# A change to a kernel

A Trainium2 kernel in raw Bass. Each change is traced through the code before it is run; then its result is given, and at the end why.

## The inputs

The reference program's inputs, by name, type and shape:

~~~text
x: float32 [32, 32, 512]
condB_coeff: float32 [32]
itok_B_0_15: int32 [32]
mask_Bx4096x4096_ik1: int32 [32, 512, 512]
L0_cond_W: float32 [512, 512]
L0_cond_b: float32 [512]
L1_cond_weights: float32 [16, 32, 32]
~~~

## The kernel

This version passes the check below.

~~~python
from contextlib import ExitStack
import concourse.bass as bass
from concourse import mybir
F32 = mybir.dt.float32
I32 = mybir.dt.int32
ALU = mybir.AluOpType
ACT = mybir.ActivationFunctionType
AX_X = mybir.AxisListType.X
P = 128
def cond_resid_kernel(
    nc: bass.Bass,
    x: bass.AP,
    coeff: bass.AP,
    cond: bass.AP,
    mask: bass.AP,
    W: bass.AP,
    bias: bass.AP,
    weights: bass.AP,
    out: bass.AP,
):
    B, S, D = x.shape
    NCOND, C, _ = weights.shape
    T = D // P
    BG = P // S
    G = B // BG
    SLOTS = 2 * BG
    MIX_FREE = 1
    LAST = G - 1
    HALF = D // 2
    GAP = P // NCOND
    assert S == C == 32 and T == BG == 4 and G % 2 == 0 and B * S == 2 * T * P and 2 * NCOND == C
    x_v = x.rearrange("b s d -> (b s) d").rearrange("(n p r) d -> n p (r d)", n=2, r=T)
    out_v = out.rearrange("(g b) s d -> g (b s) d", b=BG)
    mask_v = mask.rearrange("b (p t) o -> b p (t o)", p=P)
    w_v = W.rearrange("(p q) i -> p q i", q=T)
    cw_v = weights.rearrange("n c d -> n (c d)")
    with ExitStack() as ctx:
        def sb(name, shape, dt=F32):
            return ctx.enter_context(nc.sbuf_tensor(name, shape, dt))
        def pb(name, shape):
            return ctx.enter_context(nc.psum_tensor(name, shape, F32))
        def sem(name):
            return ctx.enter_context(nc.semaphore(name))
        raw = sb("raw", [P, SLOTS, T * D], I32)
        sgn = sb("sgn", [P, BG, T * D])
        x_in = sb("x_in", [P, 2, T * D])
        xT = sb("xT", [P, T, B * S])
        x1 = sb("x1", [P, BG, D])
        y = sb("y", [P, G, D])
        w_in = y[:, 0:T, :]
        cw = y[:, T:T + C * C // D, :].rearrange("n a e -> n (a e)")
        wT = sb("wT", [P, T * D])
        w2 = sb("w2", [P, B, C])
        w2r = sb("w2r", [P, G, BG * C])
        x_now = sb("x_now", [P, BG, T * S])
        w2_now = sb("w2_now", [P, BG * C])
        ident = sb("ident", [P, P])
        ident_c = sb("ident_c", [P, C])
        kq = sb("kq", [P, 1])
        ones = sb("ones", [C, P])
        row = sb("row", [1, 2 * B])
        cond_row = sb("cond_row", [1, B], I32)
        wrap = sb("wrap", [1, 2 * B])
        bias_row = sb("bias_row", [1, D])
        bias_all = sb("bias_all", [P, D])
        twice_c = sb("twice_c", [P, B])
        minus_c = sb("minus_c", [P, B])
        onehot = sb("onehot", [P, T, B])
        acc = [pb(f"acc{n}", [P, D]) for n in range(BG)]
        mix = pb("mix", [P, D])
        spare = pb("spare", [P, D])
        gat = [pb(f"gat{n}", [P, D]) for n in range(2)]
        xtr = [[spare, acc[0], acc[1], acc[2]], [acc[3], spare, acc[0], acc[1]]]
        half_landed = [sem(f"half_landed{n}") for n in range(2)]
        mask_landed = [sem(f"mask_landed{n}") for n in range(SLOTS)]
        w_landed = sem("w_landed")
        x_landed = [sem(f"x_landed{n}") for n in range(2)]
        small_landed = sem("small_landed")
        cw_zero = sem("cw_zero")
        cw_landed = sem("cw_landed")
        ident_zero = sem("ident_zero")
        ident_ready = sem("ident_ready")
        kq_ready = sem("kq_ready")
        ones_ready = sem("ones_ready")
        table_step = sem("table_step")
        row_ready = sem("row_ready")
        bc_done = sem("bc_done")
        bias_done = sem("bias_done")
        bias_ready = sem("bias_ready")
        coeff_ready = sem("coeff_ready")
        onehot_ready = sem("onehot_ready")
        gather_done = sem("gather_done")
        w2_turned = sem("w2_turned")
        w2_ready = sem("w2_ready")
        staged = sem("staged")
        staged_w2 = sem("staged_w2")
        wT_done = sem("wT_done")
        wT_act = sem("wT_act")
        wT_dve = sem("wT_dve")
        xtr_done = sem("xtr_done")
        xT_act = sem("xT_act")
        xT_dve = sem("xT_dve")
        signs = sem("signs")
        acc_done = sem("acc_done")
        x1_ready = sem("x1_ready")
        mix_done = sem("mix_done")
        y_ready = sem("y_ready")
        stored = sem("stored")
        last_stored = sem("last_stored")
        block = ctx.enter_context(nc.Block())
        @block.sync
        def _(sp):
            def load_mask(b):
                if b >= SLOTS:
                    sp.wait_ge(signs, 2 * (b - SLOTS) + 2)
                sp.dma_start(raw[:, b % SLOTS, :], mask_v[b, :, :]).then_inc(mask_landed[b % SLOTS], 16)
            def store(g):
                sp.wait_ge(y_ready, MIX_FREE + g + 1)
                sp.dma_start(out_v[g, :, :], y[:, g, :]).then_inc(stored, 16)
            sp.dma_start(w_in, w_v).then_inc(w_landed, 16)
            sp.dma_start(x_in[:, 0, :], x_v[0, :, :]).then_inc(x_landed[0], 16)
            sp.dma_start(x_in[:, 1, :], x_v[1, :, :]).then_inc(x_landed[1], 16)
            for b in range(B - 1):
                load_mask(b)
            sp.wait_ge(signs, 2 * (B - 1 - SLOTS) + 2)
            for n in range(2):
                lo = 2 * D * n
                sp.dma_start(raw[:, SLOTS - 1, lo:lo + 2 * D], mask_v[B - 1, :, lo:lo + 2 * D])\
                    .then_inc(half_landed[n], 16)
            for g in range(LAST):
                store(g)
            sp.wait_ge(y_ready, MIX_FREE + LAST + 1)
            sp.dma_start(out_v[LAST, 0:P - S, :], y[0:P - S, LAST, :]).then_inc(last_stored, 16)
            sp.wait_ge(y_ready, MIX_FREE + LAST + 2)
            sp.dma_start(out_v[LAST, P - S:P, 0:HALF], y[P - S:P, LAST, 0:HALF]).then_inc(last_stored, 16)
            sp.wait_ge(last_stored, 48)
            sp.wait_ge(stored, 16 * LAST)
        @block.gpsimd
        def _(pool):
            nc.gpsimd.memset(ident[:, :], 0.0).then_inc(ident_zero, 1)
            pool.wait_ge(ident_zero, 1)
            nc.gpsimd.affine_select(out=ident[:, :], in_=ident[:, :], compare_op=ALU.not_equal, fill=1.0,
                                    base=0, pattern=[[-1, P]], channel_multiplier=1).then_inc(ident_ready, 1)
            nc.gpsimd.iota(kq[:, :], [[0, 1]], base=0, channel_multiplier=1,
                           allow_small_or_imprecise_dtypes=True).then_inc(kq_ready, 1)
            pool.wait_ge(table_step, 1)
            pool.wait_ge(w2_turned, 2)
            nc.gpsimd.tensor_tensor(
                w2r[:, :, :].rearrange("p g (b d) -> p g b d", b=BG),
                w2[:, :, :].rearrange("p (g b) d -> p g b d", b=BG),
                ident_c[:, :].unsqueeze(1).unsqueeze(1).to_broadcast([P, G, BG, C]),
                ALU.add).then_inc(w2_ready, 1)
        @block.scalar
        def _(act):
            act.dma_start(cond_row[:, :], cond.unsqueeze(0)).then_inc(small_landed, 16)
            act.dma_start(row[:, B:2 * B], coeff.unsqueeze(0)).then_inc(small_landed, 16)
            act.dma_start(bias_row[:, :], bias.unsqueeze(0)).then_inc(small_landed, 16)
            act.wait_ge(cw_zero, 1)
            act.dma_start(cw[0:P:GAP, :], cw_v).then_inc(cw_landed, 16)
            for t in range(0, T, 2):
                act.wait_ge(wT_done, t + 1)
                nc.scalar.activation(wT[:, D * t:D * t + D], acc[t][:, :], ACT.Copy).then_inc(wT_act, 1)
            def copy_x(n, t):
                act.wait_ge(xtr_done, T * n + t + 1)
                nc.scalar.activation(xT[:, t, D * n:D * n + D], xtr[n][t][:, :], ACT.Copy).then_inc(xT_act, 1)
            for n in range(2):
                copy_x(n, 0)
                copy_x(n, 2)
            act.wait_ge(bias_done, 1)
            nc.scalar.activation(bias_all[:, :], mix[:, :], ACT.Copy).then_inc(bias_ready, 1)
            def stage(b):
                nc.scalar.activation(x_now[:, b % BG, :].rearrange("p (t s) -> p t s", t=T),
                                     xT[:, :, S * b:S * b + S], ACT.Copy).then_inc(staged, 1)
            def evacuate(b):
                g, j = b // BG, b % BG
                act.wait_ge(acc_done, b + 1)
                if j == 0 and g > 0:
                    act.wait_ge(mix_done, g)
                nc.scalar.activation(x1[:, j, :], acc[j][:, :], ACT.Copy).then_inc(x1_ready, 1)
            act.wait_ge(xT_act, 4)
            act.wait_ge(xT_dve, 4)
            for b in range(BG):
                stage(b)
            for b in range(B - 1):
                evacuate(b)
                if b + BG < B:
                    stage(b + BG)
                if b % BG == 0:
                    act.wait_ge(w2_ready, 1)
                    nc.scalar.activation(w2_now[:, :], w2r[:, b // BG, :], ACT.Copy).then_inc(staged_w2, 1)
            act.wait_ge(acc_done, B)
            for lo in (0, HALF):
                nc.scalar.activation(x1[:, BG - 1, lo:lo + HALF], acc[3][:, lo:lo + HALF], ACT.Copy)\
                    .then_inc(x1_ready, 1)
            act.wait_ge(y_ready, MIX_FREE + LAST + 3)
            act.dma_start(out_v[LAST, P - S:P, HALF:D], y[P - S:P, LAST, HALF:D]).then_inc(last_stored, 16)
        @block.vector
        def _(dve):
            nc.vector.nop().then_inc(y_ready, MIX_FREE)
            nc.vector.memset(ones[:, :], 1.0).then_inc(ones_ready, 1)
            nc.vector.memset(cw, 0.0).then_inc(cw_zero, 1)
            dve.wait_ge(ident_ready, 1)
            nc.vector.tensor_reduce(ident_c[:, :], ident[:, :].rearrange("p (k c) -> p c k", c=C),
                                    AX_X, ALU.add).then_inc(table_step, 1)
            dve.wait_ge(small_landed, 48)
            nc.vector.tensor_scalar(wrap[:, 0:B], cond_row[:, :], 0.0, float(NCOND), ALU.is_lt, ALU.mult)\
                .then_inc(table_step, 1)
            dve.wait_ge(table_step, 2)
            nc.vector.tensor_tensor(wrap[:, B:2 * B], cond_row[:, :], wrap[:, 0:B], ALU.add)\
                .then_inc(table_step, 1)
            dve.wait_ge(table_step, 3)
            nc.vector.tensor_scalar(row[:, 0:B], wrap[:, B:2 * B], 0.0, float(NCOND - 1), ALU.max, ALU.min)\
                .then_inc(row_ready, 1)
            def copy_w(t):
                dve.wait_ge(wT_done, t + 1)
                nc.vector.tensor_copy(wT[:, D * t:D * t + D], acc[t][:, :]).then_inc(wT_dve, 1)
            copy_w(1)
            dve.wait_ge(bc_done, 1)
            dve.wait_ge(kq_ready, 1)
            nc.vector.tensor_scalar(onehot[:, :, :], mix[:, 0:B].unsqueeze(1).to_broadcast([P, T, B]),
                                    float(GAP), kq[:, 0:1], ALU.mult, ALU.is_equal).then_inc(onehot_ready, 1)
            nc.vector.tensor_scalar(twice_c[:, :], mix[:, B:2 * B], 2.0, None, ALU.mult).then_inc(coeff_ready, 1)
            nc.vector.tensor_scalar(minus_c[:, :], mix[:, B:2 * B], -1.0, None, ALU.mult).then_inc(coeff_ready, 1)
            copy_w(3)
            def copy_x(n, t):
                dve.wait_ge(xtr_done, T * n + t + 1)
                nc.vector.tensor_copy(xT[:, t, D * n:D * n + D], xtr[n][t][:, :]).then_inc(xT_dve, 1)
            def convert(b):
                dve.wait_ge(mask_landed[b % SLOTS], 16 * (b // SLOTS) + 16)
                if b >= BG:
                    dve.wait_ge(acc_done, b - BG + 1)
                nc.vector.tensor_scalar(sgn[:, b % BG, :], raw[:, b % SLOTS, :], twice_c[:, b:b + 1],
                                        minus_c[:, b:b + 1], ALU.mult, ALU.add).then_inc(signs, 2)
            def convert_half(n):
                lo = 2 * D * n
                dve.wait_ge(half_landed[n], 16)
                dve.wait_ge(acc_done, B - BG)
                nc.vector.tensor_scalar(sgn[:, BG - 1, lo:lo + 2 * D], raw[:, SLOTS - 1, lo:lo + 2 * D],
                                        twice_c[:, B - 1:B], minus_c[:, B - 1:B], ALU.mult, ALU.add)\
                    .then_inc(signs, 1)
            def turn_weights(n):
                dve.wait_ge(gather_done, 1)
                nc.vector.transpose(
                    w2[:, :, n * NCOND:n * NCOND + NCOND].rearrange("p b d -> p d b"),
                    gat[n][:, :].rearrange("p (d c) -> p d c", c=C)).then_inc(w2_turned, 1)
            def finish(g, bank, p0, p1, lo, hi):
                nc.vector.scalar_tensor_tensor(y[p0:p1, g, lo:hi], bias_all[p0:p1, lo:hi],
                                               gat[0][p0:p1, 0:1], bank, ALU.mult, ALU.add).then_inc(y_ready, 1)
            copy_x(0, 1)
            copy_x(0, 3)
            turn_weights(0)
            turn_weights(1)
            copy_x(1, 1)
            copy_x(1, 3)
            dve.wait_ge(coeff_ready, 2)
            for b in range(BG + 1):
                convert(b)
            dve.wait_ge(bias_ready, 1)
            for g in range(LAST):
                convert(BG * g + BG + 1)
                dve.wait_ge(mix_done, g + 1)
                finish(g, mix[:, :], 0, P, 0, D)
                convert(BG * g + BG + 2)
                if g < LAST - 1:
                    convert(BG * g + BG + 3)
                    convert(BG * g + BG + 4)
            convert_half(0)
            convert_half(1)
            dve.wait_ge(mix_done, G)
            finish(LAST, mix[0:P - S, :], 0, P - S, 0, D)
            dve.wait_ge(mix_done, G + 1)
            finish(LAST, acc[0][P - S:P, 0:HALF], P - S, P, 0, HALF)
            dve.wait_ge(mix_done, G + 2)
            finish(LAST, acc[1][P - S:P, 0:HALF], P - S, P, HALF, D)
        @block.tensor
        def _(pe):
            def linear(g, j):
                pe.wait_ge(staged, BG * g + j + 1)
                for t in range(T):
                    nc.tensor.matmul(acc[j][S * t:S * t + S, :], x_now[:, j, S * t:S * t + S],
                                     wT[:, D * t:D * t + D], start=True, stop=False)
            def signed(g, j, half):
                pe.wait_ge(signs, 2 * BG * g + 2 * j + 1 + half)
                for t in range(2 * half, 2 * half + 2):
                    last = nc.tensor.matmul(acc[j][S * t:S * t + S, :], x_now[:, j, S * t:S * t + S],
                                            sgn[:, j, D * t:D * t + D], start=False, stop=True)
                return last
            def sample(g, j):
                linear(g, j)
                signed(g, j, 0)
                signed(g, j, 1).then_inc(acc_done, 1)
            def second(bank, j, lo, w):
                return nc.tensor.matmul(bank[S * j:S * j + S, 0:w], w2_now[:, C * j:C * j + C],
                                        x1[:, j, lo:lo + w], start=True, stop=True)
            def column_sums():
                nc.tensor.matmul(gat[0][:, 0:1], w2_now[0:C, :], ones[0:C, 0:1], start=True, stop=True)
            def transpose_w(t):
                for q in range(T):
                    to = acc[t][:, :].rearrange("p (a q) -> p q a", q=T)[:, q, :]
                    block_w = w_in[:, q, :].rearrange("p (a t) -> p t a", t=T)[:, t, :]
                    if q == t:
                        nc.tensor.matmul(to, block_w, ident[:, :], start=True, stop=False)
                        last = nc.tensor.matmul(to, ident[:, :], ident[:, :], start=False, stop=True)
                    else:
                        last = nc.tensor.transpose(to, block_w, ident[:, :])
                last.then_inc(wT_done, 1)
            def transpose_x(n, t):
                for r in range(T):
                    last = nc.tensor.transpose(xtr[n][t][:, :].rearrange("p (i r) -> p r i", r=T)[:, r, :],
                                               x_in[:, n, D * r:D * r + D].rearrange("p (a t) -> p t a", t=T)[:, t, :],
                                               ident[:, :])
                last.then_inc(xtr_done, 1)
            pe.wait_ge(ident_ready, 1)
            pe.wait_ge(w_landed, 16)
            transpose_w(0)
            transpose_w(1)
            pe.wait_ge(ones_ready, 1)
            pe.wait_ge(row_ready, 1)
            nc.tensor.matmul(mix[:, 0:2 * B], ones[0:1, :], row[:, :], start=True, stop=True).then_inc(bc_done, 1)
            transpose_w(2)
            transpose_w(3)
            pe.wait_ge(x_landed[0], 16)
            transpose_x(0, 0)
            pe.wait_ge(wT_act, 1)
            transpose_x(0, 1)
            pe.wait_ge(wT_dve, 1)
            transpose_x(0, 2)
            pe.wait_ge(wT_act, 2)
            transpose_x(0, 3)
            pe.wait_ge(onehot_ready, 1)
            pe.wait_ge(cw_landed, 16)
            for n in range(2):
                last = nc.tensor.matmul(
                    gat[n][:, :], onehot[:, :, :].rearrange("n t b -> n (t b)"),
                    cw.rearrange("n (c d) -> n d c", c=C)[:, n * NCOND:n * NCOND + NCOND, :],
                    start=True, stop=True)
            last.then_inc(gather_done, 1)
            pe.wait_ge(x_landed[1], 16)
            pe.wait_ge(wT_dve, 2)
            transpose_x(1, 0)
            pe.wait_ge(xT_act, 1)
            transpose_x(1, 1)
            pe.wait_ge(xT_dve, 1)
            transpose_x(1, 2)
            pe.wait_ge(xT_act, 2)
            transpose_x(1, 3)
            pe.wait_ge(coeff_ready, 2)
            nc.tensor.matmul(mix[:, :], ones[0:1, :], bias_row[:, :], start=True, stop=True).then_inc(bias_done, 1)
            for j in range(BG - 1):
                sample(0, j)
            pe.wait_ge(w2_turned, 2)
            with pe.Fori(0, LAST) as g:
                sample(g, BG - 1)
                sample(g + 1, 0)
                pe.wait_ge(staged_w2, g + 1)
                pe.wait_ge(x1_ready, BG * g + BG)
                pe.wait_ge(y_ready, MIX_FREE + g)
                column_sums()
                for j in range(BG):
                    last = second(mix, j, 0, D)
                last.then_inc(mix_done, 1)
                for j in range(1, BG - 1):
                    sample(g + 1, j)
            linear(LAST, BG - 1)
            pe.wait_ge(staged_w2, G)
            pe.wait_ge(y_ready, MIX_FREE + LAST)
            column_sums()
            pe.wait_ge(x1_ready, B - 2)
            for j in range(BG - 2):
                second(mix, j, 0, D)
            signed(LAST, BG - 1, 0)
            pe.wait_ge(x1_ready, B - 1)
            second(mix, BG - 2, 0, D).then_inc(mix_done, 1)
            signed(LAST, BG - 1, 1).then_inc(acc_done, 1)
            for n, (bank, lo) in enumerate([(acc[0], 0), (acc[1], HALF)]):
                pe.wait_ge(x1_ready, B + n)
                second(bank, BG - 1, lo, HALF).then_inc(mix_done, 1)
_INS = ["x", "condB_coeff", "itok_B_0_15", "mask_Bx4096x4096_ik1", "L0_cond_W", "L0_cond_b", "L1_cond_weights"]
def kernel(**inputs):
    import numpy as _np
    import concourse.bacc as _bacc
    from concourse import mybir as _mybir
    from concourse.bass_utils import run_bass_kernel_spmd as _run
    nc = _bacc.Bacc("TRN2", target_bir_lowering=False, num_devices=1)
    arrays, args = {}, []
    for name in _INS:
        a = _np.ascontiguousarray(inputs[name])
        arrays[f"in_{name}_dram"] = a
        args.append(nc.dram_tensor(f"in_{name}_dram", a.shape, _mybir.dt.from_np(a.dtype), kind="ExternalInput").ap())
    out = nc.dram_tensor("out_dram", inputs["x"].shape, _mybir.dt.float32, kind="ExternalOutput").ap()
    cond_resid_kernel(nc, *args, out)
    r = _run(nc, [arrays], core_ids=[0])
    return r.results[0]["out_dram"]
~~~

## The check

Each version is built for the chip and then run in the instruction-level simulator with its race detector on. The run must end, and the outputs must be finite and agree with the reference within bounds. A version can fail by a data race, a semaphore race, a deadlock, NaN or inf, wrong values, a read of memory that it has not written, or a refusal by the build. The simulator fills memory that was never written with NaN and refuses most reads of bytes that still belong to an earlier tile.

## Change 1, to the kernel above

~~~diff
--- before.py
+++ after.py
@@ -24,10 +24,10 @@
     BG = P // S
     G = B // BG
     SLOTS = 2 * BG
-    MIX_FREE = 1
     LAST = G - 1
-    HALF = D // 2
     GAP = P // NCOND
+    STEP = T * SLOTS
+    GROUP = STEP // 2
     assert S == C == 32 and T == BG == 4 and G % 2 == 0 and B * S == 2 * T * P and 2 * NCOND == C
     x_v = x.rearrange("b s d -> (b s) d").rearrange("(n p r) d -> n p (r d)", n=2, r=T)
     out_v = out.rearrange("(g b) s d -> g (b s) d", b=BG)
@@ -42,20 +42,19 @@
         def sem(name):
             return ctx.enter_context(nc.semaphore(name))
         raw = sb("raw", [P, SLOTS, T * D], I32)
-        sgn = sb("sgn", [P, BG, T * D])
-        x_in = sb("x_in", [P, 2, T * D])
+        sgn = sb("sgn", [P, SLOTS, T * D])
+        x_in = sgn[:, SLOTS - 2:SLOTS, :]
+        ones_w = sgn[:, 0, :]
         xT = sb("xT", [P, T, B * S])
-        x1 = sb("x1", [P, BG, D])
+        x1 = sb("x1", [P, SLOTS, D])
+        w_in = x1[:, 0:T, :]
+        cw = x1[:, T:T + C * C // D, :].rearrange("n a e -> n (a e)")
         y = sb("y", [P, G, D])
-        w_in = y[:, 0:T, :]
-        cw = y[:, T:T + C * C // D, :].rearrange("n a e -> n (a e)")
-        wT = sb("wT", [P, T * D])
+        wT = sb("wT", [P, T, D])
         w2 = sb("w2", [P, B, C])
-        w2r = sb("w2r", [P, G, BG * C])
-        x_now = sb("x_now", [P, BG, T * S])
-        w2_now = sb("w2_now", [P, BG * C])
+        x_now = sb("x_now", [P, 2, T, P])
+        w2_now = sb("w2_now", [P, 2, BG * C])
         ident = sb("ident", [P, P])
-        ident_c = sb("ident_c", [P, C])
         kq = sb("kq", [P, 1])
         ones = sb("ones", [C, P])
         row = sb("row", [1, 2 * B])
@@ -66,20 +65,21 @@
         twice_c = sb("twice_c", [P, B])
         minus_c = sb("minus_c", [P, B])
         onehot = sb("onehot", [P, T, B])
-        acc = [pb(f"acc{n}", [P, D]) for n in range(BG)]
-        mix = pb("mix", [P, D])
-        spare = pb("spare", [P, D])
-        gat = [pb(f"gat{n}", [P, D]) for n in range(2)]
-        xtr = [[spare, acc[0], acc[1], acc[2]], [acc[3], spare, acc[0], acc[1]]]
+        acc = pb("acc", [P, BG, D])
+        mix = pb("mix", [P, 2, D])
+        gat = pb("gat", [P, 2, D])
+        mask_landed = [sem(f"mask_landed{n}") for n in range(SLOTS)]
         half_landed = [sem(f"half_landed{n}") for n in range(2)]
-        mask_landed = [sem(f"mask_landed{n}") for n in range(SLOTS)]
         w_landed = sem("w_landed")
         x_landed = [sem(f"x_landed{n}") for n in range(2)]
         small_landed = sem("small_landed")
         cw_zero = sem("cw_zero")
         cw_landed = sem("cw_landed")
+        cw_ready = sem("cw_ready")
         ident_zero = sem("ident_zero")
         ident_ready = sem("ident_ready")
+        ones_w_zero = sem("ones_w_zero")
+        ones_w_ready = sem("ones_w_ready")
         kq_ready = sem("kq_ready")
         ones_ready = sem("ones_ready")
         table_step = sem("table_step")
@@ -91,15 +91,12 @@
         onehot_ready = sem("onehot_ready")
         gather_done = sem("gather_done")
         w2_turned = sem("w2_turned")
-        w2_ready = sem("w2_ready")
-        staged = sem("staged")
-        staged_w2 = sem("staged_w2")
         wT_done = sem("wT_done")
-        wT_act = sem("wT_act")
-        wT_dve = sem("wT_dve")
+        wT_ready = sem("wT_ready")
         xtr_done = sem("xtr_done")
         xT_act = sem("xT_act")
         xT_dve = sem("xT_dve")
+        staged = sem("staged")
         signs = sem("signs")
         acc_done = sem("acc_done")
         x1_ready = sem("x1_ready")
@@ -110,30 +107,26 @@
         block = ctx.enter_context(nc.Block())
         @block.sync
         def _(sp):
-            def load_mask(b):
+            sp.dma_start(w_in, w_v).then_inc(w_landed, 16)
+            for n in range(2):
+                sp.dma_start(x_in[:, n, :], x_v[n, :, :]).then_inc(x_landed[n], 16)
+            for b in range(B - 1):
                 if b >= SLOTS:
-                    sp.wait_ge(signs, 2 * (b - SLOTS) + 2)
+                    sp.wait_ge(acc_done, b - SLOTS + 1)
                 sp.dma_start(raw[:, b % SLOTS, :], mask_v[b, :, :]).then_inc(mask_landed[b % SLOTS], 16)
-            def store(g):
-                sp.wait_ge(y_ready, MIX_FREE + g + 1)
-                sp.dma_start(out_v[g, :, :], y[:, g, :]).then_inc(stored, 16)
-            sp.dma_start(w_in, w_v).then_inc(w_landed, 16)
-            sp.dma_start(x_in[:, 0, :], x_v[0, :, :]).then_inc(x_landed[0], 16)
-            sp.dma_start(x_in[:, 1, :], x_v[1, :, :]).then_inc(x_landed[1], 16)
-            for b in range(B - 1):
-                load_mask(b)
-            sp.wait_ge(signs, 2 * (B - 1 - SLOTS) + 2)
+            sp.wait_ge(acc_done, B - SLOTS)
             for n in range(2):
                 lo = 2 * D * n
                 sp.dma_start(raw[:, SLOTS - 1, lo:lo + 2 * D], mask_v[B - 1, :, lo:lo + 2 * D])\
                     .then_inc(half_landed[n], 16)
             for g in range(LAST):
-                store(g)
-            sp.wait_ge(y_ready, MIX_FREE + LAST + 1)
+                sp.wait_ge(y_ready, STEP + GROUP * (g + 1))
+                sp.dma_start(out_v[g, :, :], y[:, g, :]).then_inc(stored, 16)
+            sp.wait_ge(y_ready, STEP + GROUP * G)
             sp.dma_start(out_v[LAST, 0:P - S, :], y[0:P - S, LAST, :]).then_inc(last_stored, 16)
-            sp.wait_ge(y_ready, MIX_FREE + LAST + 2)
-            sp.dma_start(out_v[LAST, P - S:P, 0:HALF], y[P - S:P, LAST, 0:HALF]).then_inc(last_stored, 16)
-            sp.wait_ge(last_stored, 48)
+            sp.wait_ge(y_ready, STEP + GROUP * (G + 1))
+            sp.dma_start(out_v[LAST, P - S:P, :], y[P - S:P, LAST, :]).then_inc(last_stored, 16)
+            sp.wait_ge(last_stored, 32)
             sp.wait_ge(stored, 16 * LAST)
         @block.gpsimd
         def _(pool):
@@ -141,15 +134,30 @@
             pool.wait_ge(ident_zero, 1)
             nc.gpsimd.affine_select(out=ident[:, :], in_=ident[:, :], compare_op=ALU.not_equal, fill=1.0,
                                     base=0, pattern=[[-1, P]], channel_multiplier=1).then_inc(ident_ready, 1)
+            nc.gpsimd.memset(ones_w, 0.0).then_inc(ones_w_zero, 1)
+            pool.wait_ge(ones_w_zero, 1)
+            ones_tp = ones_w.rearrange("p (t o) -> p t o", t=T)
+            nc.gpsimd.affine_select(out=ones_tp, in_=ones_tp, compare_op=ALU.not_equal, fill=1.0,
+                                    base=0, pattern=[[1, T], [-1, D]], channel_multiplier=T)\
+                .then_inc(ones_w_ready, 1)
             nc.gpsimd.iota(kq[:, :], [[0, 1]], base=0, channel_multiplier=1,
                            allow_small_or_imprecise_dtypes=True).then_inc(kq_ready, 1)
-            pool.wait_ge(table_step, 1)
-            pool.wait_ge(w2_turned, 2)
-            nc.gpsimd.tensor_tensor(
-                w2r[:, :, :].rearrange("p g (b d) -> p g b d", b=BG),
-                w2[:, :, :].rearrange("p (g b) d -> p g b d", b=BG),
-                ident_c[:, :].unsqueeze(1).unsqueeze(1).to_broadcast([P, G, BG, C]),
-                ALU.add).then_inc(w2_ready, 1)
+            pool.wait_ge(cw_landed, 16)
+            nc.gpsimd.tensor_scalar(cw[:, 0:C * C:C + 1], cw[:, 0:C * C:C + 1], 1.0, None, ALU.add)\
+                .then_inc(cw_ready, 1)
+            for g in range(G):
+                if g == 0:
+                    pool.wait_ge(xT_act, 2)
+                elif g == G // 2:
+                    pool.wait_ge(xT_act, 3)
+                    pool.wait_ge(xT_dve, 1)
+                if g >= 2:
+                    pool.wait_ge(mix_done, 2 * g - 2)
+                nc.gpsimd.tensor_copy(x_now[:, g % 2, :, :], xT[:, :, P * g:P * g + P]).then_inc(staged, GROUP // 2)
+                if g == 0:
+                    pool.wait_ge(w2_turned, 2)
+                nc.gpsimd.tensor_copy(w2_now[:, g % 2, :].rearrange("p (b d) -> p b d", b=BG),
+                                      w2[:, BG * g:BG * g + BG, :]).then_inc(staged, GROUP // 2)
         @block.scalar
         def _(act):
             act.dma_start(cond_row[:, :], cond.unsqueeze(0)).then_inc(small_landed, 16)
@@ -157,224 +165,160 @@
             act.dma_start(bias_row[:, :], bias.unsqueeze(0)).then_inc(small_landed, 16)
             act.wait_ge(cw_zero, 1)
             act.dma_start(cw[0:P:GAP, :], cw_v).then_inc(cw_landed, 16)
-            for t in range(0, T, 2):
-                act.wait_ge(wT_done, t + 1)
-                nc.scalar.activation(wT[:, D * t:D * t + D], acc[t][:, :], ACT.Copy).then_inc(wT_act, 1)
-            def copy_x(n, t):
-                act.wait_ge(xtr_done, T * n + t + 1)
-                nc.scalar.activation(xT[:, t, D * n:D * n + D], xtr[n][t][:, :], ACT.Copy).then_inc(xT_act, 1)
-            for n in range(2):
-                copy_x(n, 0)
-                copy_x(n, 2)
+            def copy_x(n, t, banks):
+                act.wait_ge(xtr_done, T * n + t + 2)
+                nc.scalar.activation(xT[:, t:t + 2, D * n:D * n + D], banks, ACT.Copy).then_inc(xT_act, 1)
+            copy_x(0, 0, mix[:, :, :])
+            copy_x(0, 2, gat[:, :, :])
+            copy_x(1, 0, acc[:, 0:2, :])
             act.wait_ge(bias_done, 1)
-            nc.scalar.activation(bias_all[:, :], mix[:, :], ACT.Copy).then_inc(bias_ready, 1)
-            def stage(b):
-                nc.scalar.activation(x_now[:, b % BG, :].rearrange("p (t s) -> p t s", t=T),
-                                     xT[:, :, S * b:S * b + S], ACT.Copy).then_inc(staged, 1)
+            nc.scalar.activation(bias_all[:, :], gat[:, 0, :], ACT.Copy).then_inc(bias_ready, 1)
             def evacuate(b):
-                g, j = b // BG, b % BG
                 act.wait_ge(acc_done, b + 1)
-                if j == 0 and g > 0:
-                    act.wait_ge(mix_done, g)
-                nc.scalar.activation(x1[:, j, :], acc[j][:, :], ACT.Copy).then_inc(x1_ready, 1)
-            act.wait_ge(xT_act, 4)
-            act.wait_ge(xT_dve, 4)
-            for b in range(BG):
-                stage(b)
-            for b in range(B - 1):
+                nc.scalar.activation(x1[:, b % SLOTS, :], acc[:, b % BG, :], ACT.Copy).then_inc(x1_ready, T)
+            def convert_slice(b, t):
+                lo = D * t
+                nc.scalar.activation(sgn[:, b % SLOTS, lo:lo + D], raw[:, b % SLOTS, lo:lo + D], ACT.Identity,
+                                     bias=minus_c[:, b:b + 1], scale=twice_c[:, b:b + 1]).then_inc(signs, 1)
+            for b in range(B - 3):
                 evacuate(b)
-                if b + BG < B:
-                    stage(b + BG)
-                if b % BG == 0:
-                    act.wait_ge(w2_ready, 1)
-                    nc.scalar.activation(w2_now[:, :], w2r[:, b // BG, :], ACT.Copy).then_inc(staged_w2, 1)
-            act.wait_ge(acc_done, B)
-            for lo in (0, HALF):
-                nc.scalar.activation(x1[:, BG - 1, lo:lo + HALF], acc[3][:, lo:lo + HALF], ACT.Copy)\
-                    .then_inc(x1_ready, 1)
-            act.wait_ge(y_ready, MIX_FREE + LAST + 3)
-            act.dma_start(out_v[LAST, P - S:P, HALF:D], y[P - S:P, LAST, HALF:D]).then_inc(last_stored, 16)
+            act.wait_ge(mask_landed[SLOTS - 2], 16 * (B // SLOTS))
+            convert_slice(B - 2, T - 1)
+            evacuate(B - 3)
+            act.wait_ge(half_landed[0], 16)
+            convert_slice(B - 1, 1)
+            evacuate(B - 2)
+            evacuate(B - 1)
         @block.vector
         def _(dve):
-            nc.vector.nop().then_inc(y_ready, MIX_FREE)
+            nc.vector.memset(cw, 0.0).then_inc(cw_zero, 1)
             nc.vector.memset(ones[:, :], 1.0).then_inc(ones_ready, 1)
-            nc.vector.memset(cw, 0.0).then_inc(cw_zero, 1)
-            dve.wait_ge(ident_ready, 1)
-            nc.vector.tensor_reduce(ident_c[:, :], ident[:, :].rearrange("p (k c) -> p c k", c=C),
-                                    AX_X, ALU.add).then_inc(table_step, 1)
+            dve.nop().then_inc(y_ready, STEP)
             dve.wait_ge(small_landed, 48)
             nc.vector.tensor_scalar(wrap[:, 0:B], cond_row[:, :], 0.0, float(NCOND), ALU.is_lt, ALU.mult)\
                 .then_inc(table_step, 1)
-            dve.wait_ge(table_step, 2)
+            dve.wait_ge(table_step, 1)
             nc.vector.tensor_tensor(wrap[:, B:2 * B], cond_row[:, :], wrap[:, 0:B], ALU.add)\
                 .then_inc(table_step, 1)
-            dve.wait_ge(table_step, 3)
+            dve.wait_ge(table_step, 2)
             nc.vector.tensor_scalar(row[:, 0:B], wrap[:, B:2 * B], 0.0, float(NCOND - 1), ALU.max, ALU.min)\
                 .then_inc(row_ready, 1)
-            def copy_w(t):
-                dve.wait_ge(wT_done, t + 1)
-                nc.vector.tensor_copy(wT[:, D * t:D * t + D], acc[t][:, :]).then_inc(wT_dve, 1)
-            copy_w(1)
             dve.wait_ge(bc_done, 1)
             dve.wait_ge(kq_ready, 1)
-            nc.vector.tensor_scalar(onehot[:, :, :], mix[:, 0:B].unsqueeze(1).to_broadcast([P, T, B]),
+            nc.vector.tensor_scalar(onehot[:, :, :], gat[:, 1, 0:B].unsqueeze(1).to_broadcast([P, T, B]),
                                     float(GAP), kq[:, 0:1], ALU.mult, ALU.is_equal).then_inc(onehot_ready, 1)
-            nc.vector.tensor_scalar(twice_c[:, :], mix[:, B:2 * B], 2.0, None, ALU.mult).then_inc(coeff_ready, 1)
-            nc.vector.tensor_scalar(minus_c[:, :], mix[:, B:2 * B], -1.0, None, ALU.mult).then_inc(coeff_ready, 1)
-            copy_w(3)
-            def copy_x(n, t):
-                dve.wait_ge(xtr_done, T * n + t + 1)
-                nc.vector.tensor_copy(xT[:, t, D * n:D * n + D], xtr[n][t][:, :]).then_inc(xT_dve, 1)
-            def convert(b):
-                dve.wait_ge(mask_landed[b % SLOTS], 16 * (b // SLOTS) + 16)
-                if b >= BG:
-                    dve.wait_ge(acc_done, b - BG + 1)
-                nc.vector.tensor_scalar(sgn[:, b % BG, :], raw[:, b % SLOTS, :], twice_c[:, b:b + 1],
-                                        minus_c[:, b:b + 1], ALU.mult, ALU.add).then_inc(signs, 2)
-            def convert_half(n):
-                lo = 2 * D * n
-                dve.wait_ge(half_landed[n], 16)
-                dve.wait_ge(acc_done, B - BG)
-                nc.vector.tensor_scalar(sgn[:, BG - 1, lo:lo + 2 * D], raw[:, SLOTS - 1, lo:lo + 2 * D],
-                                        twice_c[:, B - 1:B], minus_c[:, B - 1:B], ALU.mult, ALU.add)\
-                    .then_inc(signs, 1)
-            def turn_weights(n):
+            nc.vector.tensor_scalar(twice_c[:, :], gat[:, 1, B:2 * B], 2.0, None, ALU.mult).then_inc(coeff_ready, 1)
+            nc.vector.tensor_scalar(minus_c[:, :], gat[:, 1, B:2 * B], -1.0, None, ALU.mult).then_inc(coeff_ready, 1)
+            dve.wait_ge(ones_w_ready, 1)
+            for t in range(0, T, 2):
+                dve.wait_ge(wT_done, t + 2)
+                nc.vector.tensor_tensor(wT[:, t:t + 2, :], acc[:, t:t + 2, :],
+                                        ones_w.rearrange("p (t o) -> p t o", t=T)[:, t:t + 2, :], ALU.add)\
+                    .then_inc(wT_ready, 1)
+            dve.wait_ge(xtr_done, 2 * T)
+            nc.vector.tensor_copy(xT[:, 2:T, D:2 * D], acc[:, 2:T, :]).then_inc(xT_dve, 1)
+            for n in range(2):
                 dve.wait_ge(gather_done, 1)
                 nc.vector.transpose(
                     w2[:, :, n * NCOND:n * NCOND + NCOND].rearrange("p b d -> p d b"),
-                    gat[n][:, :].rearrange("p (d c) -> p d c", c=C)).then_inc(w2_turned, 1)
-            def finish(g, bank, p0, p1, lo, hi):
-                nc.vector.scalar_tensor_tensor(y[p0:p1, g, lo:hi], bias_all[p0:p1, lo:hi],
-                                               gat[0][p0:p1, 0:1], bank, ALU.mult, ALU.add).then_inc(y_ready, 1)
-            copy_x(0, 1)
-            copy_x(0, 3)
-            turn_weights(0)
-            turn_weights(1)
-            copy_x(1, 1)
-            copy_x(1, 3)
+                    mix[:, n, :].rearrange("p (d c) -> p d c", c=C)).then_inc(w2_turned, 1)
+            def convert(b, t0, t1):
+                lo, hi = D * t0, D * t1
+                nc.vector.tensor_scalar(sgn[:, b % SLOTS, lo:hi], raw[:, b % SLOTS, lo:hi], twice_c[:, b:b + 1],
+                                        minus_c[:, b:b + 1], ALU.mult, ALU.add).then_inc(signs, t1 - t0)
+            def finish(g, p0, p1):
+                nc.vector.scalar_tensor_tensor(y[p0:p1, g, :], bias_all[p0:p1, :], gat[p0:p1, g % 2, 0:1],
+                                               mix[p0:p1, g % 2, :], ALU.mult, ALU.add).then_inc(y_ready, GROUP)
             dve.wait_ge(coeff_ready, 2)
-            for b in range(BG + 1):
-                convert(b)
-            dve.wait_ge(bias_ready, 1)
-            for g in range(LAST):
-                convert(BG * g + BG + 1)
-                dve.wait_ge(mix_done, g + 1)
-                finish(g, mix[:, :], 0, P, 0, D)
-                convert(BG * g + BG + 2)
-                if g < LAST - 1:
-                    convert(BG * g + BG + 3)
-                    convert(BG * g + BG + 4)
-            convert_half(0)
-            convert_half(1)
-            dve.wait_ge(mix_done, G)
-            finish(LAST, mix[0:P - S, :], 0, P - S, 0, D)
-            dve.wait_ge(mix_done, G + 1)
-            finish(LAST, acc[0][P - S:P, 0:HALF], P - S, P, 0, HALF)
-            dve.wait_ge(mix_done, G + 2)
-            finish(LAST, acc[1][P - S:P, 0:HALF], P - S, P, HALF, D)
+            dve.wait_ge(wT_ready, 2)
+            for b in range(B - 1):
+                dve.wait_ge(mask_landed[b % SLOTS], 16 * (b // SLOTS) + 16)
+                convert(b, 0, T if b < B - 2 else T - 1)
+                if b == BG:
+                    dve.wait_ge(bias_ready, 1)
+                if b % BG == 0 and b > 0:
+                    dve.wait_ge(mix_done, 2 * (b // BG))
+                    finish(b // BG - 1, 0, P)
+            dve.wait_ge(half_landed[0], 16)
+            convert(B - 1, 0, 1)
+            dve.wait_ge(half_landed[1], 16)
+            convert(B - 1, 2, T)
+            dve.wait_ge(mix_done, 2 * G - 1)
+            finish(LAST, 0, P - S)
+            dve.wait_ge(mix_done, 2 * G)
+            finish(LAST, P - S, P)
         @block.tensor
         def _(pe):
-            def linear(g, j):
-                pe.wait_ge(staged, BG * g + j + 1)
-                for t in range(T):
-                    nc.tensor.matmul(acc[j][S * t:S * t + S, :], x_now[:, j, S * t:S * t + S],
-                                     wT[:, D * t:D * t + D], start=True, stop=False)
-            def signed(g, j, half):
-                pe.wait_ge(signs, 2 * BG * g + 2 * j + 1 + half)
-                for t in range(2 * half, 2 * half + 2):
-                    last = nc.tensor.matmul(acc[j][S * t:S * t + S, :], x_now[:, j, S * t:S * t + S],
-                                            sgn[:, j, D * t:D * t + D], start=False, stop=True)
-                return last
-            def sample(g, j):
-                linear(g, j)
-                signed(g, j, 0)
-                signed(g, j, 1).then_inc(acc_done, 1)
-            def second(bank, j, lo, w):
-                return nc.tensor.matmul(bank[S * j:S * j + S, 0:w], w2_now[:, C * j:C * j + C],
-                                        x1[:, j, lo:lo + w], start=True, stop=True)
-            def column_sums():
-                nc.tensor.matmul(gat[0][:, 0:1], w2_now[0:C, :], ones[0:C, 0:1], start=True, stop=True)
-            def transpose_w(t):
+            pe.wait_ge(ident_ready, 1)
+            pe.wait_ge(w_landed, 16)
+            for t in range(T):
                 for q in range(T):
-                    to = acc[t][:, :].rearrange("p (a q) -> p q a", q=T)[:, q, :]
-                    block_w = w_in[:, q, :].rearrange("p (a t) -> p t a", t=T)[:, t, :]
-                    if q == t:
-                        nc.tensor.matmul(to, block_w, ident[:, :], start=True, stop=False)
-                        last = nc.tensor.matmul(to, ident[:, :], ident[:, :], start=False, stop=True)
-                    else:
-                        last = nc.tensor.transpose(to, block_w, ident[:, :])
+                    last = nc.tensor.transpose(acc[:, t, :].rearrange("p (a q) -> p q a", q=T)[:, q, :],
+                                               w_in[:, q, :].rearrange("p (a t) -> p t a", t=T)[:, t, :],
+                                               ident[:, :])
                 last.then_inc(wT_done, 1)
-            def transpose_x(n, t):
+            pe.wait_ge(ones_ready, 1)
+            pe.wait_ge(row_ready, 1)
+            nc.tensor.matmul(gat[:, 1, 0:2 * B], ones[0:1, :], row[:, :], start=True, stop=True).then_inc(bc_done, 1)
+            def transpose_x(n, t, bank):
                 for r in range(T):
-                    last = nc.tensor.transpose(xtr[n][t][:, :].rearrange("p (i r) -> p r i", r=T)[:, r, :],
+                    last = nc.tensor.transpose(bank.rearrange("p (i r) -> p r i", r=T)[:, r, :],
                                                x_in[:, n, D * r:D * r + D].rearrange("p (a t) -> p t a", t=T)[:, t, :],
                                                ident[:, :])
                 last.then_inc(xtr_done, 1)
-            pe.wait_ge(ident_ready, 1)
-            pe.wait_ge(w_landed, 16)
-            transpose_w(0)
-            transpose_w(1)
-            pe.wait_ge(ones_ready, 1)
-            pe.wait_ge(row_ready, 1)
-            nc.tensor.matmul(mix[:, 0:2 * B], ones[0:1, :], row[:, :], start=True, stop=True).then_inc(bc_done, 1)
-            transpose_w(2)
-            transpose_w(3)
             pe.wait_ge(x_landed[0], 16)
-            transpose_x(0, 0)
-            pe.wait_ge(wT_act, 1)
-            transpose_x(0, 1)
-            pe.wait_ge(wT_dve, 1)
-            transpose_x(0, 2)
-            pe.wait_ge(wT_act, 2)
-            transpose_x(0, 3)
+            transpose_x(0, 0, mix[:, 0, :])
+            transpose_x(0, 1, mix[:, 1, :])
+            transpose_x(0, 2, gat[:, 0, :])
             pe.wait_ge(onehot_ready, 1)
-            pe.wait_ge(cw_landed, 16)
+            pe.wait_ge(coeff_ready, 2)
+            transpose_x(0, 3, gat[:, 1, :])
+            pe.wait_ge(x_landed[1], 16)
+            pe.wait_ge(wT_ready, 2)
+            for t in range(T):
+                transpose_x(1, t, acc[:, t, :])
+            pe.wait_ge(xT_act, 2)
+            nc.tensor.matmul(gat[:, 0, :], ones[0:1, :], bias_row[:, :], start=True, stop=True).then_inc(bias_done, 1)
+            pe.wait_ge(cw_ready, 1)
             for n in range(2):
                 last = nc.tensor.matmul(
-                    gat[n][:, :], onehot[:, :, :].rearrange("n t b -> n (t b)"),
+                    mix[:, n, :], onehot[:, :, :].rearrange("n t b -> n (t b)"),
                     cw.rearrange("n (c d) -> n d c", c=C)[:, n * NCOND:n * NCOND + NCOND, :],
                     start=True, stop=True)
             last.then_inc(gather_done, 1)
-            pe.wait_ge(x_landed[1], 16)
-            pe.wait_ge(wT_dve, 2)
-            transpose_x(1, 0)
-            pe.wait_ge(xT_act, 1)
-            transpose_x(1, 1)
+            def linear(g, j):
+                for t in range(T):
+                    nc.tensor.matmul(acc[S * t:S * t + S, j, :], x_now[:, g, t, S * j:S * j + S], wT[:, t, :],
+                                     start=True, stop=False)
+            def signed(g, j):
+                for t in range(T):
+                    last = nc.tensor.matmul(acc[S * t:S * t + S, j, :], x_now[:, g, t, S * j:S * j + S],
+                                            sgn[:, BG * g + j, D * t:D * t + D], start=False, stop=True)
+                last.then_inc(acc_done, 1)
+            def second(g, j):
+                return nc.tensor.matmul(mix[S * j:S * j + S, g, :], w2_now[:, g, C * j:C * j + C],
+                                        x1[:, BG * g + j, :], start=True, stop=True)
+            pe.wait_ge(xT_act, 3)
             pe.wait_ge(xT_dve, 1)
-            transpose_x(1, 2)
-            pe.wait_ge(xT_act, 2)
-            transpose_x(1, 3)
-            pe.wait_ge(coeff_ready, 2)
-            nc.tensor.matmul(mix[:, :], ones[0:1, :], bias_row[:, :], start=True, stop=True).then_inc(bias_done, 1)
-            for j in range(BG - 1):
-                sample(0, j)
-            pe.wait_ge(w2_turned, 2)
-            with pe.Fori(0, LAST) as g:
-                sample(g, BG - 1)
-                sample(g + 1, 0)
-                pe.wait_ge(staged_w2, g + 1)
-                pe.wait_ge(x1_ready, BG * g + BG)
-                pe.wait_ge(y_ready, MIX_FREE + g)
-                column_sums()
-                for j in range(BG):
-                    last = second(mix, j, 0, D)
-                last.then_inc(mix_done, 1)
-                for j in range(1, BG - 1):
-                    sample(g + 1, j)
-            linear(LAST, BG - 1)
-            pe.wait_ge(staged_w2, G)
-            pe.wait_ge(y_ready, MIX_FREE + LAST)
-            column_sums()
-            pe.wait_ge(x1_ready, B - 2)
-            for j in range(BG - 2):
-                second(mix, j, 0, D)
-            signed(LAST, BG - 1, 0)
-            pe.wait_ge(x1_ready, B - 1)
-            second(mix, BG - 2, 0, D).then_inc(mix_done, 1)
-            signed(LAST, BG - 1, 1).then_inc(acc_done, 1)
-            for n, (bank, lo) in enumerate([(acc[0], 0), (acc[1], HALF)]):
-                pe.wait_ge(x1_ready, B + n)
-                second(bank, BG - 1, lo, HALF).then_inc(mix_done, 1)
+            pe.wait_ge(bias_ready, 1)
+            with nc.Fori(0, STEP * (G // 2), STEP, engines=bass.OrderedEngineSet([pe.engine]),
+                         hint_back_edge=True) as turn:
+                for g in range(2):
+                    at = GROUP * g
+                    pe.wait_ge(staged, turn + (at + GROUP // 2))
+                    for j in range(BG):
+                        linear(g, j)
+                        pe.wait_ge(signs, turn + (at + T * j + T))
+                        signed(g, j)
+                    pe.wait_ge(staged, turn + (at + GROUP))
+                    pe.wait_ge(y_ready, turn + (at + GROUP))
+                    nc.tensor.matmul(gat[:, g, 0:1], w2_now[0:C, g, :], ones[0:C, 0:1], start=True, stop=True)
+                    pe.wait_ge(x1_ready, turn + (at + T * (BG - 1)))
+                    for j in range(BG - 1):
+                        last = second(g, j)
+                    last.then_inc(mix_done, 1)
+                    pe.wait_ge(x1_ready, turn + (at + GROUP))
+                    second(g, BG - 1).then_inc(mix_done, 1)
 _INS = ["x", "condB_coeff", "itok_B_0_15", "mask_Bx4096x4096_ik1", "L0_cond_W", "L0_cond_b", "L1_cond_weights"]
 def kernel(**inputs):
     import numpy as _np
~~~

### Trace

1. The diff, hunk by hunk.
   - Constants: `MIX_FREE` and `HALF` go; `STEP` and `GROUP` come.
   - SBUF: `sgn` and `x1` get 8 slots. `x_in` and `ones_w` alias `sgn`; `w_in` and `cw` alias `x1`. `x_now` and `w2_now` are double buffered; `w2r` and `ident_c` go.
   - PSUM: `acc` (4 banks), `mix` (2) and `gat` (2).
   - Semaphores: `cw_ready`, `ones_w_*` and `wT_ready` are new; several are removed.
   - SP: mask loads wait on `acc_done`, and store thresholds are rescaled.
   - Pool: builds `ones_w`, adds the diagonal to `cw`, and stages `x_now`/`w2_now`.
   - ACT: paired copies, evacuation, and two mask slices through `convert_slice`.
   - DVE: wT additions, `convert` with counts, `finish`.
   - PE: one loop over two groups per turn.

2. Sizes: S=32, P=128, D=512, B=32, G=8, SLOTS=8, STEP=32, GROUP=16. Large SBUF tensors in KiB: raw 64, sgn 64, xT 16, x1 16, y 16, wT 8, w2 4, x_now 4, w2_now 1, biases 4, and about 2.5 of small ones. That is near 199.5 against about 208, so it fits. PSUM is 4+2+2 = 8 banks exactly.

3. Does the `sgn` alias lose data? `ones_w` is slot 0. `convert(0)` comes after `wT_ready` 2, when both additions have read it. `x_in` is slots 6 and 7, and DVE waited `xtr_done` 8 before any convert, so all x transposes are over. Closed by `dve.wait_ge(xtr_done, 2 * T)`.

4. Does the `x1` alias lose data? `w_in` (slots 0-3) and `cw` (slots 4-5) are last read by PE before the first sample. ACT writes `x1` only after `acc_done` 1. The chain on `cw` is DVE memset, ACT DMA after `cw_zero`, Pool add after `cw_landed`, PE after `cw_ready`. The slice 0:1024:33 names 32 elements, c == d. Closed.

5. Are the identities right? `ones_w` is 1 where 4p+t-o = 0, and wT[p,t,o] is W[o,4p+t], so the addition lies on the diagonal. The onehot picks one `cw` row, whose diagonal now carries 1, replacing the `ident_c` addition. The DVE addition has one PSUM and one SBUF input, which is legal. Pool touches only SBUF.

6. Setup PSUM. The broadcast uses gat bank 1, and `transpose_x(0, 3, ...)` waits `onehot_ready` and `coeff_ready` 2 before rewriting it. The acc banks are rewritten after `wT_ready` 2. The bias matmul on gat bank 0 waits `xT_act` 2, which also frees mix for the gathers. The first samples wait `xT_act` 3 and `xT_dve` 1. Each reuse has its wait.

7. Loop counts for group k, with turn = 32*(k//2).
   - `staged` waits 16k+8 and 16k+16; Pool adds 8+8 per group.
   - `y_ready` waits 16k+16: 16 and 32 are met by the initial 32, and k=2 needs 48, which is finish(0). For k=7, 128 needs finish(5).
   - `x1_ready` waits 16k+12 and 16k+16, at 4 per evacuation. The end of each group thus frees all four acc banks for the next.
   - Pool g=2 waits `mix_done` 2, so group 0 has read `x_now[0]` and `w2_now[0]`.
   - Final stores need 32+128 = 160 and 176, which the finishes reach.
   No cycle appears.

8. Slot reuse. Mask b=8 waits `acc_done` 1, so `signed` of sample 0 is complete, and so is its conversion. `convert(8)` waits that DMA, which also frees sgn slot 0. At b=31 the halves wait `acc_done` 24, which is sample 23, the previous user of slot 7. For x1, `acc_done` b+1 follows the second matmuls of the earlier group in PE order; the Trainium skill's page "TensorE: Matmul & The Clock Gate" states that matmuls complete in program order. Closed.

9. Last `finish(LAST, 0, P - S)` reads mix bank 1 on partitions 0-95 while `second(7, 3)` writes partitions 96-127. The Trainium skill, "PSUM — Partial Sum Buffer", says different quadrants of one bank may be accessed together and that `start` clears only the written quadrants. By that rule it is allowed.

10. `signs` now has two incrementing engines. PE waits `turn + (at + T * j + T)`, or 4(b+1). For b up to 29 only DVE increments, reaching 120. For b=30, DVE's `convert(b, 0, ... T - 1)` adds 3, giving 123, and ACT's `convert_slice(B - 2, T - 1)` adds 1. PE's wait for sample 30 is 96+16+8+4 = 124. Can something else supply the last 1?

11. After `convert(30, 0, 3)` DVE does no finish, since 30 % 4 = 2. It waits `half_landed[0]` and runs `convert(B - 1, 0, 1)`, adding 1, so 124. Does `half_landed[0]` depend on ACT's slice? SP issues the half after `acc_done` 24 and behind mask 30's issue only. ACT reaches the slice after `evacuate(28)` (`acc_done` 29) and `mask_landed[6]` 64. Nothing makes DVE wait for ACT here; its last gate is `mix_done` 14 before finish(6), and that group 6 milestone precedes the slice.

12. Does PE hold back by another wait? Sample 30 is behind sample 29, whose wait is 120. Within group 7, PE waits on no `x1_ready` until after sample 31's signed matmuls. So the wait of 124 can pass with DVE's 120+3+1 while ACT has not written sgn slot 6, columns 1536-2047. PE's t=3 `signed` matmul would then read sample 22's signs there. In the other order, ACT's increment meets it. The same wait can be met by different increments, on different engines.

13. Sample 31 waits 128, the sum of every increment (124 for samples 0 to 30, then 1 from DVE, 1 from ACT, 2 from DVE), so that wait alone is unambiguous. ACT's `twice_c`/`minus_c` reads are ordered through `acc_done`, because PE waited `coeff_ready`.

14. Weighing: aliases, banks, counts and reuse close. The open place is `signs` at 124, where an ACT increment for sample 30 and a DVE increment for sample 31 are interchangeable. Timing may often put ACT first, since mask transfers are slow, so wrong values need not show. The ambiguity itself exists on every schedule, and the detector should report it on the semaphore; the unordered read of `sgn` is its consequence. The forecast is a semaphore race.

Verdict before the run: it fails with a semaphore race (chance of passing: 12 in 100).

### Result

The version failed with a semaphore race.

~~~text
SemaphoreRace: DVE (I-363) increments semaphore 138:signs from 124 to 125 and is not ordered after PE (I-528)'s wait for it >= 124, which can be met by Activation (I-247) (incremented it to 121) and also by this update: on hardware the wait may pass after either.
~~~

## Trying a fix

Steps 10 to 12 found it: PE's wait 124 counts ACT's 121, yet DVE's sample-31 update (124 to 125) could replace it. The patch makes the sample-31 increments on both engines follow 124. ACT's first slice likewise waits for `signs` 120; PE's wait for 120 does not count it.

~~~diff
--- before.py
+++ after.py
@@ -184,7 +184,9 @@
                 evacuate(b)
             act.wait_ge(mask_landed[SLOTS - 2], 16 * (B // SLOTS))
+            act.wait_ge(signs, T * (B - 2))
             convert_slice(B - 2, T - 1)
             evacuate(B - 3)
             act.wait_ge(half_landed[0], 16)
+            act.wait_ge(signs, T * (B - 1))
             convert_slice(B - 1, 1)
             evacuate(B - 2)
@@ -241,4 +243,5 @@
                     finish(b // BG - 1, 0, P)
             dve.wait_ge(half_landed[0], 16)
+            dve.wait_ge(signs, T * (B - 1))
             convert(B - 1, 0, 1)
             dve.wait_ge(half_landed[1], 16)
~~~

Now 120 needs DVE's first thirty conversions, and 124 needs DVE's three and ACT's one for sample 30; every sample-31 increment follows both. The wait for 128 still counts everything. ACT's first slice needs only `acc_done` 29, mask 30 and `signs` 120, none of which depends on the new DVE wait, so no cycle appears. The remaining risk is a second fault hidden elsewhere, such as mix bank sharing in the last finish. Chance of passing: 82 in 100.

The patched version passed the check.

The run confirms that the three waits together satisfy the check; none was tested alone, and the patched version was not run on a chip. DVE's wait removes the fault that the message reports. ACT's two waits are not needed to keep the data right: neither 120 nor 124 can be reached without DVE's 4 or 3. Without them, though, ACT's increments would be ordered neither after the waits that do not count them nor after all the increments that those waits count, so the run does not show that the check would pass with DVE's wait alone. Given up is some overlap between the engines' last slices; a separate semaphore for ACT's slices was another place.

## Why change 1 failed

The rule comes from the message: different unordered updates must not be able to meet one wait. An increment that a wait does not count is safe when it is ordered after the wait, or after the increments that the wait counts; it races only when it is ordered after neither. Before the change DVE alone raised `signs`, in program order, so a later increment could not stand in for a missing one.

By the code, a run on the chip could give wrong values: PE's t=3 matmul may read columns 1536-2047 of `sgn` slot 6 before ACT writes them, getting sample 22's scaled signs. Not run.

The trace in hindsight. The forecast was right. Step 12 decided it, with the count from step 10 and the missing order from step 11. The result settles step 14's expectation that the report would name the semaphore. It does not show step 12's early read of `sgn`: in this run ACT had already raised the count. The patched version kept the split of the slices and the shared semaphore, and passed with order added.

To carry over. When part of a producer's work moves to another engine but keeps the same counting semaphore, check for each wait whether the first engine's next increment can stand in for the second engine's missing one.
